# A change to a kernel

A Trainium2 kernel in Tile. Each change is traced through the code before it is run; then its result is given, and at the end why.

## The inputs

From the reference program:

~~~python
kernel_name = 'mk_adj_preln_d2_adj_512_bb5bd6'
~~~

The reference program's inputs, by name, type and shape:

~~~text
x: float32 [64, 256, 512]
adj: float32 [64, 256, 256]
L0_gnn_Wq_w: float32 [512, 512]
L0_gnn_Wq_b: float32 [512]
L0_gnn_Wk_w: float32 [512, 512]
L0_gnn_Wk_b: float32 [512]
L0_gnn_Wv_w: float32 [512, 512]
L0_gnn_Wv_b: float32 [512]
L1_gnn_W: float32 [512, 512]
L1_gnn_b: float32 [512]
~~~

## The kernel

This version passes the check below.

~~~python
from contextlib import ExitStack
import concourse.bass as bass
import concourse.tile as tile
from concourse import mybir
from concourse.bass import ts
from concourse.masks import make_identity
from concourse._compat import with_exitstack
F32 = mybir.dt.float32
AF = mybir.ActivationFunctionType
ALU = mybir.AluOpType
AX = mybir.AxisListType
@with_exitstack
def kernel_body(
    ctx: ExitStack,
    tc: tile.TileContext,
    x: bass.AP,
    adj: bass.AP,
    wq: bass.AP,
    bq: bass.AP,
    wk: bass.AP,
    bk: bass.AP,
    wv: bass.AP,
    bv: bass.AP,
    w1: bass.AP,
    b1: bass.AP,
    out: bass.AP,
):
    nc = tc.nc
    P = 128
    B, N, D = x.shape
    G = 2
    NP = B // G
    NB = N // P
    Q = 32
    NQ = P // Q
    TB = G * NB
    NT = G * N
    DC = D // P
    HD = D // 2
    EPS = 1e-5
    A11, A12, A22, S1, S2, S3, S4 = range(7)
    const = ctx.enter_context(tc.tile_pool(name="const", bufs=1))
    xp = ctx.enter_context(tc.tile_pool(name="xp", bufs=2))
    hp = ctx.enter_context(tc.tile_pool(name="hp", bufs=3))
    ap = ctx.enter_context(tc.tile_pool(name="ap", bufs=2))
    p1 = ctx.enter_context(tc.tile_pool(name="p1", bufs=1))
    p2 = ctx.enter_context(tc.tile_pool(name="p2", bufs=2))
    sm = ctx.enter_context(tc.tile_pool(name="sm", bufs=4))
    dr = ctx.enter_context(tc.tile_pool(name="dr", bufs=2, space=bass.MemoryType.DRAM))
    ps_m = ctx.enter_context(tc.tile_pool(name="ps_m", bufs=6, space=bass.MemoryType.PSUM))
    ps_k = ctx.enter_context(tc.tile_pool(name="ps_k", bufs=1, space=bass.MemoryType.PSUM))
    x_tiles, a_tiles, q_tiles = {}, {}, {}
    sub, add, mult = ALU.subtract, ALU.add, ALU.mult
    def of_graph(tile_, g):
        return tile_.rearrange("p (nb g) k -> p g nb k", g=G)[:, g]
    def in_dram(t, p, g):
        return t[G * p + g].rearrange("(nb p) k -> p nb k", p=P)
    def load_x(p):
        x_tiles[p] = xp.tile([P, TB, D], F32, tag="x", name=f"x_{p}")
        for g in range(G):
            nc.sync.dma_start(of_graph(x_tiles[p], g), in_dram(x, p, g))
    feats = {}
    def load_features(p):
        feats[p] = hp.tile([P, TB, D], F32, tag="h", name=f"h_a{p}")
        for g in range(G):
            nc.sync.dma_start(of_graph(feats[p], g), in_dram(x, p, g))
    def load_a(p):
        a_tiles[p] = ap.tile([P, TB, N], F32, tag="a", name=f"a_{p}")
        for g in range(G):
            nc.sync.dma_start(of_graph(a_tiles[p], g), in_dram(adj, p, g))
    def load_blocks(p):
        q_tiles[p] = p1.tile([P, NB, G * N // Q, Q], F32, tag="aq", name=f"aq_{p}")
        blocks = adj[G * p : G * p + G].rearrange(
            "g (j c) (kt i r) -> i c kt (g j) r", c=Q, i=NQ, r=Q
        )
        for i in range(NQ):
            nc.sync.dma_start(q_tiles[p][i * Q : (i + 1) * Q], blocks[i])
    wk_rows = p1.tile([P, DC, D], F32, tag="gT", name="wk_rows")
    wq_w1 = p1.tile([P, 7, 2, HD], F32, tag="yS", name="wq_w1")
    wq_rows = wq_w1[:, 0:DC].rearrange("p c h d -> p c (h d)")
    w1_21 = wq_w1[:, DC]
    wv_blocks = p2.tile([P, DC, D], F32, tag="hT", name="wv_blocks")
    w1_set = const.tile([P, 7, 2, HD], F32, tag="w1", name="w1_set")
    b_qk = const.tile([P, 2, DC], F32, tag="b_qk", name="b_qk")
    bqT, bkT = b_qk[:, 0], b_qk[:, 1]
    b1_all = const.tile([P, D], F32, tag="b1", name="b1_all")
    nc.gpsimd.dma_start(bqT, bq.rearrange("(c p) -> p c", p=P))
    nc.gpsimd.dma_start(bkT, bk.rearrange("(c p) -> p c", p=P))
    for first, count, half in ((0, 2, 0), (2, 2, 0), (0, 4, 1)):
        rows, cols = slice(first * P, (first + count) * P), ts(half, HD)
        for eng, tile_, w in ((nc.sync, wk_rows, wk), (nc.scalar, wq_rows, wq)):
            eng.dma_start(
                tile_[:, first : first + count, cols],
                w[rows, cols].rearrange("(c p) d -> p c d", p=P),
            )
    load_features(0)
    load_a(0)
    load_features(1)
    wv_view = wv.rearrange("(j c) (dc i r) -> i c dc j r", c=Q, i=NQ, r=Q)
    for i in range(NQ):
        nc.sync.dma_start(
            wv_blocks[i * Q : (i + 1) * Q].rearrange("p dc (j r) -> p dc j r", r=Q), wv_view[i]
        )
    load_a(1)
    def load_the_rest():
        load_features(2)
        w1_view = w1.rearrange("(j t p) (i f) -> i j p t f", p=P, t=2, f=HD)
        nc.sync.dma_start(w1_set[:, A11], w1_view[0, 0])
        nc.sync.dma_start(w1_set[:, A12], w1_view[0, 1])
        nc.sync.dma_start(w1_21, w1_view[1, 0])
        nc.sync.dma_start(w1_set[:, A22], w1_view[1, 1])
        load_blocks(0)
        load_x(0)
        spread_degrees(0)
        load_x(1)
        nc.sync.dma_start(b1_all, b1.partition_broadcast(P))
    ones_sq = const.tile([P, P], F32, tag="ones_sq", name="ones_sq")
    nc.vector.memset(ones_sq, 1.0)
    ident = const.tile([P, P], F32, tag="ident", name="ident")
    make_identity(nc, ident)
    minus_half = const.tile([P, TB], F32, tag="mhalf", name="minus_half")
    nc.gpsimd.memset(minus_half, -0.5)
    m_set = const.tile([P, 7, 2, HD], F32, tag="m", name="m_set")
    v_set = const.tile([P, 7, 2, HD], F32, tag="wv", name="v_set")
    gb = const.tile([P, DC], F32, tag="gb", name="gb")
    c_all = ps_k.tile([P, D], F32, tag="c", name="c_all")
    b1_row = ps_k.tile([P, D], F32, tag="b1_row", name="b1_row")
    s0 = const.tile([P, 1], F32, tag="s0", name="s0")
    def weight_steps(w, w21, eng=nc.vector):
        return [
            lambda: eng.tensor_tensor(w[:, S1], w21, w[:, A22], add),
            lambda: eng.tensor_tensor(w[:, S2], w[:, S1], w[:, A11], sub),
            lambda: eng.tensor_tensor(w[:, S3], w[:, A11], w21, sub),
            lambda: eng.tensor_tensor(w[:, S4], w[:, A12], w[:, S2], sub),
        ]
    def weight_sums(w, w21, eng=nc.vector):
        for step in weight_steps(w, w21, eng):
            step()
    def one_by_one(steps, last):
        for step in steps:
            with tc.issue_after(last):
                last = step().ins
        return last
    def half_of(w, w21, i, j):
        return w21 if (i, j) == (1, 0) else w[:, (A11, A12, None, A22)[2 * i + j]]
    def run_in():
        pm = ps_m.tile([P, P], F32, tag="pm", name="pm_run_in")
        for _ in range(10):
            in_order(pm, ones_sq, ones_sq, start=True, stop=True)
    def merge_query_key(behind_rows, behind_turns):
        m21 = p1.tile([P, 2, HD], F32, tag="A1", name="m21")
        for half, dcs in ((0, (0, 1)), (1, (0, 1)), (0, (2, 3)), (1, (2, 3))):
            pm = {
                dc: ps_m.tile([P, HD], F32, tag="pm", name=f"pm_mT_{dc}_{half}") for dc in dcs
            }
            for ocs in ((0, 1), (2, 3)):
                for dc in dcs:
                    for oc in ocs:
                        in_order(
                            pm[dc],
                            wq_rows[:, oc, ts(dc, P)],
                            wk_rows[:, oc, ts(half, HD)],
                            start=oc == 0,
                            stop=oc == DC - 1,
                        )
            for dc in dcs:
                to = half_of(m_set, m21, half, dc // 2)[:, dc % 2, :]
                if dc < 2 or half == 0:
                    with tc.issue_after(behind_rows):
                        behind_rows = nc.scalar.copy(to, pm[dc]).ins
                else:
                    with tc.issue_after(behind_turns):
                        behind_turns = nc.vector.tensor_copy(to, pm[dc]).ins
        return weight_steps(m_set, m21), behind_rows, behind_turns
    def weighted_rows(w, b, three, one):
        more = p1.tile([P, DC - 1, D], F32, tag=three, name=f"wr_{three}")
        acc = p1.tile([P, D], F32, tag=one, name=f"wr_{one}")
        parts_ = [acc] + [more[:, i] for i in range(DC - 1)]
        for oc in range(DC):
            last = nc.scalar.mul(parts_[oc], w[:, oc, :], b[:, oc : oc + 1])
        for oc in range(1, DC):
            added = nc.gpsimd.tensor_tensor(acc, acc, parts_[oc], add)
        return acc, last.ins, added.ins
    def bias_products():
        bb = const.tile([P, DC], F32, tag="bb", name="bb")
        nc.vector.tensor_tensor(bb, bqT, bkT, mult)
        bs = const.tile([P, 1], F32, tag="bs", name="bs")
        nc.vector.tensor_reduce(bs, bb, AX.X, add)
        return bs, *weighted_rows(wk_rows, bqT, "vS", "A0")
    def bias_terms(bs, g_rows):
        pc = ps_m.tile([P, DC + 1], F32, tag="pm", name="pc_gb")
        for dc in range(DC):
            in_order(
                pc[:, dc : dc + 1], g_rows[:, ts(dc, P)], ones_sq[:, 0:1], start=True, stop=True
            )
        in_order(pc[:, DC : DC + 1], ones_sq, bs, start=True, stop=True)
        nc.vector.tensor_copy(gb, pc[:, 0:DC])
        nc.vector.tensor_copy(s0, pc[:, DC : DC + 1])
    def query_row(c_rows):
        in_order(c_all, ones_sq, c_rows, start=True, stop=True)
    v21 = p1.tile([P, 2, HD], F32, tag="U3", name="v21")
    def value_weight_steps():
        return [
            lambda half=half, dc=dc: nc.vector.transpose(
                half_of(v_set, v21, half, dc // 2)[:, dc % 2, :], wv_blocks[:, dc, ts(half, HD)]
            )
            for half in range(2)
            for dc in range(DC)
        ]
    norms, deg, ds, terms, blocks, hTs, parts, second, sides = ({} for _ in range(9))
    flats, gTs, query_parts, weights, row_sums, turned, wTs, weight_parts, value_parts, aTs = (
        {} for _ in range(10)
    )
    measured, offsets = [], []
    last_product = [None]
    def in_order(*args, **kwargs):
        with tc.issue_after(last_product[0]) if last_product[0] else ExitStack():
            last_product[0] = nc.tensor.matmul(*args, **kwargs).ins
    def inverse_root(src, plus, name, tag="ir_r"):
        s = sm.tile([P, TB], F32, tag="ir_s", name=f"irs_{name}")
        nc.gpsimd.tensor_scalar(s, src, plus, None, add)
        r = sm.tile([P, TB], F32, tag=tag, name=f"irr_{name}")
        nc.gpsimd.tensor_tensor(r, s, minus_half, ALU.pow)
        return r
    def scale_offset(xt, name, order, scale=None):
        mv = sm.tile([P, TB, 2], F32, tag="mv", name=f"mv_{name}")
        for t in order:
            st = sm.tile([P, 6], F32, tag="st", name=f"st_{name}_{t}")
            nc.vector.bn_stats(st, xt[:, t, :])
            last = nc.vector.bn_aggr(mv[:, t, :], st)
        measured.append(last.ins)
        rd = inverse_root(mv[:, :, 1], EPS, name)
        if scale is not None:
            rs = sm.tile([P, TB], F32, tag="rs", name=f"rs_{name}")
            nc.gpsimd.tensor_tensor(rs, rd, scale, mult)
            rd = rs
        nm = sm.tile([P, TB], F32, tag="nm", name=f"nm_{name}")
        nc.gpsimd.tensor_scalar(nm, mv[:, :, 0], -1.0, None, mult)
        nb = sm.tile([P, TB], F32, tag="nb", name=f"nb_{name}")
        offsets.append(nc.gpsimd.tensor_tensor(nb, nm, rd, mult).ins)
        return rd, nb
    def normed(h, xt, rd, nb):
        for t in range(TB):
            nc.scalar.activation(
                h[:, t, :],
                xt[:, t, :],
                AF.Relu,
                bias=nb[:, t : t + 1],
                scale=rd[:, t : t + 1],
            )
    def measure(p):
        norms[p] = scale_offset(feats[p], f"a{p}", range(TB))
    def norm_features(p):
        normed(feats[p], feats[p], *norms[p])
    def measure_again(p):
        norms[p] = scale_offset(x_tiles[p], f"b{p}", (2, 3, 0, 1), deg[p][0])
    def claim(p):
        second[p] = hp.tile([P, TB, D], F32, tag="h", name=f"h_b{p}")
    def second_norm(p):
        normed(second[p], x_tiles[p], *norms[p])
    def degrees(p):
        sums = sm.tile([P, TB], F32, tag="deg", name=f"deg_{p}")
        measured.append(nc.vector.tensor_reduce(sums, a_tiles[p], AX.X, add).ins)
        d = inverse_root(sums, 1.0, f"d{p}", "d")
        flats[p] = dr.tile([NT], F32, tag="drow", name=f"dflat_{p}")
        nc.sync.dma_start(flats[p].rearrange("(t p) -> p t", p=P), d)
        deg[p] = d, None
    def spread_degrees(p):
        row = p1.tile([P, NT], F32, tag="drow", name=f"drow_{p}")
        nc.sync.dma_start(row, flats[p].partition_broadcast(P))
        deg[p] = deg[p][0], row
    def weigh_degrees(p):
        a, (d, row) = a_tiles[p], deg[p]
        s = sm.tile([P, TB], F32, tag="s", name=f"s_{p}")
        scratch = p1.tile([P, N], F32, tag="ad", name=f"ad_{p}")
        row_of = row.rearrange("p (nb g q) -> p g nb q", g=G, q=P)
        for t in range(TB):
            nc.vector.scalar_tensor_tensor(
                scratch.rearrange("p (nb q) -> p nb q", q=P),
                a[:, t, :].rearrange("p (nb q) -> p nb q", q=P),
                1.0,
                row_of[:, t % G],
                mult,
                mult,
                accum_out=s[:, t : t + 1],
            )
        nc.vector.tensor_tensor(s, s, d, add)
        ds[p] = sm.tile([P, TB], F32, tag="ds", name=f"ds_{p}")
        nc.vector.tensor_tensor(ds[p], s, d, mult)
    def add_graph_bias(p):
        xt = x_tiles[p]
        for t in range(TB):
            nc.vector.scalar_tensor_tensor(
                xt[:, t, :], b1_row, ds[p][:, t : t + 1], xt[:, t, :], mult, add
            )
    def find_terms(p):
        acc = sm.tile([P, TB], F32, tag="ka", name=f"ka_{p}")
        scratch = p1.tile([P, D], F32, tag="gS", name=f"hc_{p}")
        for t in range(TB):
            nc.vector.scalar_tensor_tensor(
                scratch, feats[p][:, t, :], 1.0, c_all, mult, mult, accum_out=acc[:, t : t + 1]
            )
        terms[p] = sm.tile([P, TB], F32, tag="ks", name=f"ks_{p}")
        nc.vector.tensor_scalar(terms[p], acc, s0[:, 0:1], None, add)
    def turn_blocks(p):
        blocks[p] = p1.tile([P, TB, D], F32, tag="hq", name=f"hq_{p}")
        for t in range(TB):
            nc.vector.transpose(blocks[p][:, t, :], feats[p][:, t, :])
    def transpose_features(p):
        hTs[p] = p2.tile([P, DC, NT], F32, tag="hT", name=f"hT_{p}")
        for t in range(TB):
            pt = ps_m.tile([P, DC, P], F32, tag="pm", name=f"pt_h_{p}_{t}")
            for dc in range(DC):
                with tc.issue_after(last_product[0]):
                    turn = nc.tensor.transpose(pt[:, dc, :], feats[p][:, t, ts(dc, P)], ident)
                    last_product[0] = turn.ins
            nc.scalar.copy(hTs[p][:, :, ts(t, P)], pt)
    def move(p, first, last, eng=None):
        if first == 0:
            hTs[p] = p2.tile([P, DC, NT], F32, tag="hT", name=f"hT_{p}")
        src = blocks[p].rearrange("p t (dc j c) -> p j dc t c", j=NQ, c=Q)
        dst = hTs[p].rearrange("p dc (t i c) -> p i dc t c", i=NQ, c=Q)
        for n in range(first, last):
            i, j = n // NQ, n % NQ
            copy = eng.tensor_copy if eng else nc.scalar.copy
            copy(dst[j * Q : (j + 1) * Q, i], src[i * Q : (i + 1) * Q, j])
    def left_sums(eng, parts_, s):
        a11, a12, a21, a22 = parts_
        s1, s2, s4 = (s[:, i] for i in range(3))
        eng.tensor_tensor(s1, a21, a22, add)
        eng.tensor_tensor(s2, s1, a11, sub)
        eng.tensor_tensor(a21, a11, a21, sub)
        last = eng.tensor_tensor(s4, a12, s2, sub)
        if eng is nc.gpsimd:
            read(last)
        return a11, a12, a22, s1, s2, a21, s4
    def right_steps(eng, parts_, t):
        b11, b12, b21, b22 = parts_
        t1, t2, t4 = (t[:, i] for i in range(3))
        return (b11, b21, b22, t1, t2, b12, t4), [
            lambda: eng.tensor_tensor(t1, b12, b11, sub),
            lambda: eng.tensor_tensor(t2, b22, t1, sub),
            lambda: eng.tensor_tensor(b12, b22, b12, sub),
            lambda: eng.tensor_tensor(t4, b21, t2, sub),
        ]
    def right_sums(eng, parts_, t):
        named, steps = right_steps(eng, parts_, t)
        for step in steps:
            last = step()
        if eng is nc.gpsimd:
            read(last)
        return named
    def halves(tile_):
        return [tile_[:, 2 * i : 2 * i + 2, ts(n, N)] for i in range(2) for n in range(2)]
    def feature_steps(p):
        hS = p1.tile([P, 3, 2, N], F32, tag="hS", name=f"hS_{p}")
        parts[p], steps = right_steps(nc.vector if p < 2 else nc.gpsimd, halves(hTs[p]), hS)
        return steps
    def find_feature_sums(p):
        for step in feature_steps(p):
            last = step()
        if p >= 2:
            read(last)
    def find_query_sums(p):
        gS = p1.tile([P, 3, 2, N], F32, tag="gS", name=f"gS_{p}")
        a11, a21, a12, a22 = halves(gTs[p])
        query_parts[p] = left_sums(nc.vector, (a11, a12, a21, a22), gS)
    def scale_weights(p, eng=None):
        rs = sm.tile([P, TB], F32, tag="rsum", name=f"rsum_{p}")
        nc.vector.reciprocal(rs, row_sums[p])
        for t in range(TB):
            row = weights[p][:, t // G, t % G]
            if eng:
                eng.tensor_scalar(row, row, rs[:, t : t + 1], None, mult)
            else:
                nc.scalar.mul(row, row, rs[:, t : t + 1])
    def turn_weights(p):
        turned[p] = p1.tile([P, NB, G, NB, P], F32, tag="gS", name=f"eq_{p}")
        for qb in range(NB):
            nc.vector.transpose(
                turned[p][:, qb].rearrange("p g kb k -> p (g kb k)"),
                weights[p][:, qb].rearrange("p g kb k -> p (g kb k)"),
            )
    def move_weights(p, first, last, eng=None):
        if first == 0:
            wTs[p] = p1.tile([P, NB, G, NB, P], F32, tag="wT", name=f"wT_{p}")
        src = turned[p].rearrange("p qb g kb (j c) -> p j (qb g kb) c", c=Q)
        dst = wTs[p].rearrange("p qb g kb (i c) -> p i (qb g kb) c", c=Q)
        for n in range(first, last):
            i, j = n // NQ, n % NQ
            copy = eng.tensor_copy if eng else nc.scalar.copy
            copy(dst[j * Q : (j + 1) * Q, i], src[i * Q : (i + 1) * Q, j])
    def find_weight_sums(p):
        wS = p1.tile([P, 3, G, P], F32, tag="wS", name=f"wS_{p}")
        quarters = [wTs[p][:, qb, :, kb, :] for qb in range(NB) for kb in range(NB)]
        weight_parts[p] = left_sums(nc.gpsimd, quarters, wS)
    def find_value_sums(p):
        b11, b21, b22, t1, t2, t3, t4 = value_parts[p]
        nc.gpsimd.tensor_tensor(t2, b22, t1, sub)
        read(nc.gpsimd.tensor_tensor(t4, b21, t2, sub))
    last_sums = []
    def turn_adjacency(p):
        if p < NP - 1:
            aTs[p] = p1.tile([P, NB, G, N], F32, tag="aT", name=f"aT_{p}")
        else:
            place = p2.tile([P, DC, NT], F32, tag="hT", name=f"aT_{p}")
            aTs[p] = place[:, 0:NB].rearrange("p nb (g q) -> p nb g q", g=G)
            last_sums.append(place[:, NB:DC].rearrange("p c (t g k) -> p (c t) g k", g=G, k=P))
        for kt in range(NB):
            nc.vector.transpose(
                aTs[p][:, kt].rearrange("p g q -> p (g q)"),
                q_tiles[p][:, kt].rearrange("p j r -> p (j r)"),
            )
        if p + 1 < NP:
            load_blocks(p + 1)
    def add_selves(p):
        aT = aTs[p]
        for kt in (1, 0):
            diag = aT[:, kt, :, ts(kt, P)]
            nc.gpsimd.tensor_tensor(
                diag, diag, ident.unsqueeze(1).broadcast_to([P, G, P]), add
            )
    def find_adjacency_sums(p, selves=True):
        aT = aTs[p]
        if selves:
            add_selves(p)
        if p < NP - 1:
            aS = p1.tile([P, 3, G, P], F32, tag="aS", name=f"aS_{p}")
        else:
            aS = last_sums[0]
        quarters = [aT[:, j, :, ts(i, P)] for j in range(2) for i in range(2)]
        sides[p] = right_sums(nc.gpsimd, quarters, aS)
    def find_node_sums(p):
        h = second[p]
        hbS = p1.tile([P, 3, G, HD], F32, tag="hbS", name=f"hbS_{p}")
        a11, a12, a21, a22 = (
            h[:, j * G : j * G + G, ts(i, HD)] for i in range(2) for j in range(2)
        )
        eng = nc.gpsimd if p < NP - 2 else nc.vector
        second[p] = left_sums(eng, (a11, a12, a21, a22), hbS)
    def add_value_bias(p):
        nc.gpsimd.dma_start(
            x_tiles[p],
            bv.partition_broadcast(P).unsqueeze(1).broadcast_to([P, TB, D]),
            accum_op=add,
        )
    v = const.tile([P, TB, D], F32, tag="v", name="v")
    last_read = {}
    def read(ins):
        last_read[ins.ins.engine] = ins.ins
        return ins
    def temp(tag, name):
        return p1.tile([P, 2, HD], F32, tag=tag, name=f"{tag}_{name}")
    def products(name, shape, left_of, right_of, inner):
        banks = {}
        def product(bank, left, right, start=False):
            if start:
                banks[bank] = ps_m.tile(shape, F32, tag="pm", name=f"pm_{name}_{bank}")
            for r in range(2):
                for k in range(inner):
                    in_order(
                        banks[bank][:, r],
                        left_of(left, r, k),
                        right_of(right, r, k),
                        start=start and r == 0 and k == 0,
                        stop=r == 1 and k == inner - 1,
                        skip_group_check=True,
                    )
            return banks[bank]
        return product
    def query_stage(p):
        b11, b21, b22, t1, t2, t3, t4 = parts[p]
        gT = p1.tile([P, DC, NT], F32, tag="gT", name=f"gT_{p}")
        gTs[p] = gT
        product = products(
            f"g_{p}",
            [P, 2, HD],
            lambda w, r, k: m_set[:, w, k, ts(r, P)],
            lambda part, r, k: part[:, k, :],
            2,
        )
        a, u2, u3 = (temp(tag, f"g{p}") for tag in ("A1", "U2", "U3"))
        pm = {}
        def bias(i, r):
            return gb[:, 2 * i + r : 2 * i + r + 1]
        def block(i, n):
            return gT[:, 2 * i : 2 * i + 2, ts(n, N)]
        def corner(i, n, bank, more):
            for r in range(2):
                read(
                    nc.vector.scalar_tensor_tensor(
                        block(i, n)[:, r, :], bank[:, r, :], bias(i, r), more[:, r, :], add, add
                    )
                )
        def p_1():
            pm["chain"] = product(0, A11, b11, True)
            read(nc.scalar.copy(a, pm["chain"]))
        def p_5():
            pm["rest"] = product(2, S1, t1, True)
        def p_6():
            product(0, S2, t2)
            read(nc.scalar.copy(u2, pm["chain"]))
        def p_2():
            corner(0, 0, product(1, A12, b21, True), a)
        def p_7():
            product(0, S3, t3)
            read(nc.scalar.copy(u3, pm["chain"]))
            corner(1, 1, pm["rest"], u3)
        def p_4():
            product(0, A22, t4)
            for r in range(2):
                read(
                    nc.scalar.activation(
                        block(1, 0)[:, r, :], pm["chain"][:, r, :], AF.Identity, bias=bias(1, r)
                    )
                )
        def p_3():
            product(2, S4, b22)
            corner(0, 1, pm["rest"], u2)
        return {1: p_1, 2: p_2, 3: p_3, 4: p_4, 5: p_5, 6: p_6, 7: p_7}
    def value_stage(p):
        b11, b21, b22, t1, t2, t3, t4 = parts[p]
        product = products(
            f"v_{p}",
            [P, 2, HD],
            lambda part, r, k: part[:, k, ts(r, P)],
            lambda w, r, k: v_set[:, w, k, :],
            2,
        )
        pm, t = {}, {}
        vS = p1.tile([P, 3, G, HD], F32, tag="vS", name=f"vS_{p}")
        def block(i, n):
            return v[:, 2 * n : 2 * n + 2, ts(i, HD)]
        value_parts[p] = (
            *(block(0, 0), block(0, 1), block(1, 1)), *(vS[:, 0], vS[:, 1], block(1, 0), vS[:, 2])
        )
        def p_1():
            pm["chain"] = product(0, b11, A11, True)
            t["a"] = temp("A0", f"v{p}")
            read(nc.scalar.copy(t["a"], pm["chain"]))
        def p_5():
            pm["rest"] = product(2, t1, S1, True)
        def p_6():
            product(0, t2, S2)
            t["u2"] = temp("U2", f"v{p}")
            read(nc.scalar.copy(t["u2"], pm["chain"]))
        def p_2():
            side = product(1, b21, A12, True)
            read(nc.vector.tensor_tensor(block(0, 0), side, t["a"], add))
        def p_7():
            product(0, t3, S3)
            u3 = temp("A1", f"v{p}")
            read(nc.scalar.copy(u3, pm["chain"]))
            read(nc.vector.tensor_tensor(block(1, 1), pm["rest"], u3, add))
        def p_4():
            product(0, t4, A22)
            read(nc.vector.tensor_tensor(vS[:, 0], pm["chain"], block(0, 0), sub))
            read(nc.vector.tensor_tensor(block(1, 0), block(1, 1), pm["chain"], sub))
        def p_3():
            product(2, b22, S4)
            read(nc.vector.tensor_tensor(block(0, 1), pm["rest"], t["u2"], add))
        return {1: p_1, 2: p_2, 3: p_3, 4: p_4, 5: p_5, 6: p_6, 7: p_7}
    def score_stage(p):
        a11, a12, a22, s1, s2, s3, s4 = query_parts[p]
        b11, b21, b22, t1, t2, t3, t4 = parts[p]
        e = p1.tile([P, NB, G, NB, P], F32, tag="e", name=f"e_{p}")
        sums = sm.tile([P, TB], F32, tag="esum", name=f"esum_{p}")
        weights[p], row_sums[p] = e, sums
        product = products(
            f"s_{p}",
            [P, G, P],
            lambda part, g, k: part[:, k, ts(g, P)],
            lambda part, g, k: part[:, k, ts(g, P)],
            2,
        )
        pm = {}
        def block(qb, kb):
            return e[:, qb, :, kb, :]
        first, u2, u3, c22 = block(0, 0), block(0, 1), block(1, 0), block(1, 1)
        def exponentials(qb, kb, scores):
            for g in range(G):
                t = qb * G + g
                read(
                    nc.scalar.activation(
                        block(qb, kb)[:, g], scores[:, g], AF.Exp, bias=terms[p][:, t : t + 1]
                    )
                )
        def mask(qb):
            for g in range(G):
                t = qb * G + g
                row = e[:, qb, g].rearrange("p kb k -> p (kb k)")
                read(
                    nc.vector.scalar_tensor_tensor(
                        row, row, 1.0, a_tiles[p][:, t, :], mult, mult, accum_out=sums[:, t : t + 1]
                    )
                )
        def p_1():
            pm[0] = product(0, a11, b11, True)
            read(nc.scalar.copy(first, pm[0]))
        def p_6():
            pm[1] = product(1, s2, t2, True)
            read(nc.vector.tensor_tensor(u2, pm[1], first, add))
        def p_5():
            pm[2] = product(2, s1, t1, True)
        def p_7():
            product(1, s3, t3)
            read(nc.vector.tensor_tensor(u3, pm[1], first, add))
            read(nc.vector.tensor_tensor(c22, pm[2], u3, add))
        def p_2():
            product(0, a12, b21)
            exponentials(0, 0, pm[0])
            exponentials(1, 1, c22)
        def p_4():
            pm[3] = product(3, a22, t4, True)
            read(nc.vector.tensor_tensor(u3, pm[3], u3, add))
            exponentials(1, 0, u3)
        def p_3():
            product(2, s4, b22)
            read(nc.vector.tensor_tensor(u2, pm[2], u2, add))
            exponentials(0, 1, u2)
            mask(1)
            mask(0)
        return {1: p_1, 2: p_2, 3: p_3, 4: p_4, 5: p_5, 6: p_6, 7: p_7}
    def output_stage(p):
        a11, a12, a22, s1, s2, s3, s4 = weight_parts[p]
        b11, b21, b22, t1, t2, t3, t4 = value_parts[p]
        xt = x_tiles[p]
        product = products(
            f"o_{p}",
            [P, G, HD],
            lambda part, g, k: part[:, g, :],
            lambda part, g, k: part[:, g, :],
            1,
        )
        pm = {}
        def block(n, i):
            return xt[:, n * G : n * G + G, ts(i, HD)]
        def into(n, i, bank):
            read(nc.vector.tensor_tensor(block(n, i), bank, block(n, i), add))
        def by_way_of(tag, n, i):
            more = temp(tag, f"o{p}")
            read(nc.scalar.copy(more, pm["chain"]))
            eng = nc.gpsimd if p < NP - 1 else nc.vector
            read(eng.tensor_tensor(block(n, i), block(n, i), more, add))
        def p_1():
            pm["chain"] = product(0, a11, b11, True)
            by_way_of("A0", 0, 0)
        def p_5():
            pm["rest"] = product(2, s1, t1, True)
            into(1, 1, pm["rest"])
        def p_6():
            product(0, s2, t2)
            by_way_of("A1", 0, 1)
        def p_2():
            into(0, 0, product(1, a12, b21, True))
        def p_7():
            product(0, s3, t3)
            by_way_of("U3" if p < NP - 1 else "U2", 1, 1)
        def p_4():
            product(0, a22, t4)
            into(1, 0, pm["chain"])
        def p_3():
            product(2, s4, b22)
            into(0, 1, pm["rest"])
        return {1: p_1, 2: p_2, 3: p_3, 4: p_4, 5: p_5, 6: p_6, 7: p_7}
    def neighbour_stages(p):
        xt, d = x_tiles[p], deg[p][0]
        a11, a12, a22, s1, s2, s3, s4 = second[p]
        c11, c21, c22, u1, u2, u3, u4 = sides[p]
        yS = p1.tile([P, 7, 2, N], F32, tag="yS", name=f"yS_{p}")
        b11, b21, b22, t1, t2, t3, t4 = (yS[:, i] for i in range(7))
        pm, t = {}, {}
        l_banks = {}
        def gather(bank, left, right, start=False):
            if start:
                l_banks[bank] = ps_m.tile([P, 2, G, P], F32, tag="pm", name=f"pm_l_{p}_{bank}")
            for fi in range(2):
                for g in range(G):
                    in_order(
                        l_banks[bank][:, fi, g, :],
                        left[:, g, ts(fi, P)],
                        right[:, g, :],
                        start=start and fi == 0 and g == 0,
                        stop=fi == 1 and g == 1,
                        skip_group_check=True,
                    )
            return l_banks[bank].rearrange("p f g i -> p f (g i)")
        product = products(
            f"w_{p}",
            [P, 2, HD],
            lambda part, r, k: part[:, k, ts(r, P)],
            lambda w, r, k: w1_set[:, w, k, :],
            2,
        )
        def block(i, n):
            return xt[:, n * G : n * G + G, ts(i, HD)]
        def factor(n, r):
            return d[:, n * G + r : n * G + r + 1]
        def into(i, n, bank):
            for r in range(G):
                to = block(i, n)[:, r, :]
                read(
                    nc.vector.scalar_tensor_tensor(
                        to, bank[:, r, :], factor(n, r), to, mult, add
                    )
                )
        def by_way_of(tag, i, n):
            more = temp(tag, f"w{p}")
            for r in range(G):
                read(nc.scalar.mul(more[:, r, :], pm["w"][:, r, :], factor(n, r)))
            read(nc.gpsimd.tensor_tensor(block(i, n), block(i, n), more, add))
        def l_1():
            pm["l"] = gather(0, a11, c11, True)
            read(nc.scalar.copy(b11, pm["l"]))
        def l_2():
            side = gather(1, a12, c21, True)
            read(nc.vector.tensor_tensor(b11, side, b11, add))
        def l_6():
            gather(0, s2, u2)
            t["part"] = temp("U3", f"l{p}")
            read(nc.vector.tensor_tensor(t["part"], pm["l"], b11, sub))
        def l_5():
            pm["rest"] = gather(2, s1, u1, True)
        def l_7():
            gather(0, s3, u3)
            three = temp("A0", f"l{p}")
            read(nc.scalar.copy(three, pm["l"]))
            read(nc.vector.tensor_tensor(b22, pm["rest"], three, add))
            read(nc.gpsimd.tensor_tensor(t2, b22, t["part"], sub))
        def l_4():
            gather(0, a22, u4)
            read(nc.scalar.copy(b21, pm["l"]))
        def l_3():
            gather(2, s4, c22)
            read(nc.vector.tensor_tensor(t2, t2, pm["rest"], sub))
            read(nc.vector.tensor_tensor(t1, pm["rest"], t["part"], add))
            read(nc.gpsimd.tensor_tensor(t3, t2, b11, sub))
            read(nc.gpsimd.tensor_tensor(t4, b21, t2, sub))
        def w_1():
            pm["w"] = product(0, b11, A11, True)
            by_way_of("A1", 0, 0)
        def w_2():
            into(0, 0, product(1, b21, A12, True))
        def w_6():
            product(0, t2, S2)
            by_way_of("U2", 0, 1)
        def w_5():
            pm["w_rest"] = product(2, t1, S1, True)
            into(1, 1, pm["w_rest"])
        def w_7():
            product(0, t3, S3)
            by_way_of("U3", 1, 1)
        def w_3():
            product(2, b22, S4)
            into(0, 1, pm["w_rest"])
        def w_4():
            product(0, t4, A22)
            into(1, 0, pm["w"])
        return (
            {1: l_1, 2: l_2, 3: l_3, 4: l_4, 5: l_5, 6: l_6, 7: l_7},
            {1: w_1, 2: w_2, 3: w_3, 4: w_4, 5: w_5, 6: w_6, 7: w_7},
        )
    def store(p):
        xt = x_tiles[p]
        if p < NP - 1:
            for g in range(G):
                nc.sync.dma_start(in_dram(out, p, g), of_graph(xt, g))
            return
        for i, n in ((0, 0), (1, 1), (0, 1), (1, 0)):
            for g in range(G):
                nc.sync.dma_start(
                    out[G * p + g, n * P : (n + 1) * P, ts(i, HD)], xt[:, n * G + g, ts(i, HD)]
                )
    def run(order, stages, work=None):
        begun = {}
        for token in order.split():
            letter, number = token[0], int(token[1])
            if letter not in begun:
                made = stages[letter]()
                if letter in "lwLW":
                    pair = "lw" if letter in "lw" else "LW"
                    begun[pair[0]], begun[pair[1]] = made
                else:
                    begun[letter] = made
            begun[letter][number]()
            todo = [c for c in (work or {}).get(token, ()) if c[1] < NP]
            if todo:
                with ExitStack() as behind:
                    for ins in last_read.values():
                        behind.enter_context(tc.issue_after(ins))
                    for call, p, *more in todo:
                        call(p, *more)
    def later(stage, p):
        return lambda: stage(p)
    def around(p):
        neighbours = later(neighbour_stages, p)
        return {
            "g": later(query_stage, p + 1),
            "o": later(output_stage, p),
            "v": later(value_stage, p + 1),
            "s": later(score_stage, p + 1),
            "l": neighbours,
            "w": neighbours,
        }
    def work_around(p):
        work = {
            "g1": [(move_weights, p, 8, 16)],
            "g6": [(find_weight_sums, p), (move, p + 2, 0, 4), (claim, p), (load_features, p + 3)],
            "g7": [(move, p + 2, 4, 6)],
            "o5": [(weigh_degrees, p + 1)],
            "o6": [(move, p + 2, 6, 10), (find_terms, p + 2)],
            "o7": [(move, p + 2, 10, 12), (degrees, p + 2), (add_value_bias, p + 1)],
            "v1": [(move, p + 2, 12, 16)],
            "o3": [(find_adjacency_sums, p), (measure_again, p)],
            "v5": [(find_query_sums, p + 1)],
            "v7": [(second_norm, p), (find_node_sums, p)],
            "v3": [(find_value_sums, p + 1)],
            "s3": [(spread_degrees, p + 2), (load_a, p + 3)],
            "l7": [(measure, p + 3)],
            "l4": [(scale_weights, p + 1)],
            "l3": [(find_feature_sums, p + 2)],
            "w2": [(turn_weights, p + 1)],
            "w6": [(norm_features, p + 3)],
            "w5": [(turn_adjacency, p + 1)],
            "w7": [(move_weights, p + 1, 0, 8)],
            "w3": [(turn_blocks, p + 3)],
            "w4": [(add_graph_bias, p), (store, p), (load_x, p + 2)],
        }
        if p == 0:
            work["g6"] = [(find_weight_sums, 0), (claim, 0), (load_features, 3)]
            work["g7"] = []
            work["o5"] = []
            work["o6"] = [(norm_features, 2), (find_terms, 1), (turn_blocks, 2)]
            work["o7"] = [
                (move, 2, 0, 2),
                (degrees, 2),
                (add_value_bias, 1),
            ]
            work["v1"] = [(move, 2, 2, 7)]
            work["v6"] = [(move, 2, 7, 11)]
            work["v7"] = [(move, 2, 11, 16)] + work["v7"]
            work["o3"] = [(add_selves, 0), (measure_again, 0), (find_adjacency_sums, 0, False)]
            work["l6"] = [(weigh_degrees, 1), (spread_degrees, 2), (load_a, 3)]
            work["s3"] = []
        if p == 1:
            work["g2"] = [(find_terms, 2)]
        return work
    run_in()
    bs, g_rows, last_act, last_pool = bias_products()
    with tc.issue_after(last_pool):
        measure(0)
    first_offsets = offsets[-1]
    with tc.issue_after(measured[-1]), tc.issue_after(first_offsets):
        degrees(0)
    with tc.issue_after(measured[-1]), tc.issue_after(last_pool):
        measure(1)
    last_dve = measured[-1]
    m_steps, last_act, last_dve = merge_query_key(last_act, last_dve)
    with tc.issue_after(last_act), tc.issue_after(first_offsets):
        c_rows, last_act, last_pool = weighted_rows(wq_rows, bkT, "hbS", "U2")
    load_the_rest()
    with tc.issue_after(last_act):
        norm_features(0)
        transpose_features(0)
    h_steps = feature_steps(0)
    last_dve = one_by_one(
        m_steps[:3] + h_steps[:3] + [m_steps[3], h_steps[3]]
        + value_weight_steps(),
        last_dve,
    )
    behind = ExitStack()
    behind.enter_context(tc.issue_after(last_dve))
    run(
        "g1 g5 g6 g2 g7 v1 g4 g3 v5 v6 s1 s6 s5 s7 s2 s4 s3 v7 v2 v4 v3",
        {
            "g": later(query_stage, 0),
            "v": later(value_stage, 0),
            "s": later(score_stage, 0),
        },
        {
            "g1": [(norm_features, 1)],
            "g6": [(lambda p: bias_terms(bs, g_rows), 0)],
            "g2": [(lambda p: query_row(c_rows), 0), (lambda p: weight_sums(v_set, v21), 0)],
            "g7": [(find_terms, 0)],
            "g3": [(find_query_sums, 0), (turn_blocks, 1), (degrees, 1)],
            "v5": [(move, 1, 0, 6, nc.gpsimd)],
            "v6": [(move, 1, 6, 8)],
            "s1": [(move, 1, 8, 12), (lambda p: weight_sums(w1_set, w1_21, nc.gpsimd), 0)],
            "s3": [(scale_weights, 0, nc.vector), (turn_weights, 0), (load_a, 2)],
            "v7": [(move, 1, 12, 16), (find_feature_sums, 1), (add_value_bias, 0)],
            "v2": [(move_weights, 0, 0, 8)],
            "v3": [
                (turn_adjacency, 0),
                (weigh_degrees, 0),
                (spread_degrees, 1),
                (measure, 2),
                (find_value_sums, 0),
                (lambda p: nc.scalar.copy(b1_row, b1_all), 0),
            ],
        },
    )
    behind.close()
    for p in range(NP - 2):
        run(
            "g1 g5 g6 g2 g7 o1 o5 g4 o6 g3 o2 o7 v1 o4 o3 v5 v6 v2 v7 s1 s6 v4 s5 v3 s7 "
            "l1 s2 l2 s4 l6 s3 l5 l7 w1 l4 l3 w2 w6 w5 w7 w3 w4",
            around(p),
            work_around(p),
        )
    p = NP - 2
    ends = later(neighbour_stages, NP - 1)
    run(
        "g1 g5 g6 g2 g7 o1 o5 g4 o6 g3 o2 o7 v1 o4 o3 v5 v6 s1 s6 s5 s7 s2 s4 s3 v7 v2 v4 v3 "
        "l1 l2 l6 l5 l7 O1 l4 O5 l3 O6 O2 O7 O3 O4 w1 w2 w6 w5 w7 w3 L1 w4 "
        "L2 L6 L5 L7 W1 L4 L3 W2 W6 W5 W7 W3 W4",
        {**around(p), "O": later(output_stage, NP - 1), "L": ends, "W": ends},
        {
            "g1": [(move_weights, p, 8, 16)],
            "g6": [(find_weight_sums, p)],
            "o5": [(weigh_degrees, p + 1), (turn_adjacency, p + 1)],
            "o7": [(add_value_bias, p + 1)],
            "o3": [(find_adjacency_sums, p), (find_query_sums, p + 1)],
            "s1": [(find_adjacency_sums, p + 1)],
            "s6": [(measure_again, p)],
            "s3": [(scale_weights, p + 1, nc.vector), (turn_weights, p + 1)],
            "v7": [
                (claim, p),
                (second_norm, p),
                (find_node_sums, p),
                (move_weights, p + 1, 0, 8, nc.gpsimd),
            ],
            "v3": [(move_weights, p + 1, 8, 12)],
            "l1": [
                (move_weights, p + 1, 12, 16),
                (find_weight_sums, p + 1),
                (find_value_sums, p + 1),
            ],
            "l3": [(add_graph_bias, p)],
            "O4": [(measure_again, p + 1)],
            "w6": [(claim, p + 1), (second_norm, p + 1), (find_node_sums, p + 1)],
            "w4": [(store, p)],
            "L7": [(add_graph_bias, p + 1)],
            "W4": [(store, p + 1)],
        },
    )
_INS = [
    "x",
    "adj",
    "L0_gnn_Wq_w",
    "L0_gnn_Wq_b",
    "L0_gnn_Wk_w",
    "L0_gnn_Wk_b",
    "L0_gnn_Wv_w",
    "L0_gnn_Wv_b",
    "L1_gnn_W",
    "L1_gnn_b",
]
_OUTS = [((64, 256, 512), "float32")]
def kernel(**inputs):
    import numpy as _np
    import concourse.bacc as _bacc
    import concourse.tile as _tile
    from concourse import mybir as _mybir
    from concourse.bass_utils import run_bass_kernel_spmd as _run
    nc = _bacc.Bacc("TRN2", target_bir_lowering=False, num_devices=1)
    arrays, args = {}, []
    for name in _INS:
        a = _np.ascontiguousarray(inputs[name])
        arrays[f"in_{name}_dram"] = a
        args.append(nc.dram_tensor(f"in_{name}_dram", a.shape, _mybir.dt.from_np(a.dtype), kind="ExternalInput").ap())
    for i, (shape, dtype) in enumerate(_OUTS):
        dt = _mybir.dt.from_np(_np.dtype(dtype))
        args.append(nc.dram_tensor(f"out_{i}_dram", shape, dt, kind="ExternalOutput").ap())
    with _tile.TileContext(nc) as tc:
        kernel_body(tc, *args)
    r = _run(nc, [arrays], core_ids=[0])
    got = tuple(r.results[0][f"out_{i}_dram"] for i in range(len(_OUTS)))
    return got[0]
~~~

## The check

Each version is built for the chip and then run in the instruction-level simulator with its race detector on. The run must end, and the outputs must be finite and agree with the reference within bounds. A version can fail by a data race, a semaphore race, a deadlock, NaN or inf, wrong values, a read of memory that it has not written, or a refusal by the build. The simulator fills memory that was never written with NaN and refuses most reads of bytes that still belong to an earlier tile. Tile gives a tile its slot at its first write; tiles of one tag take their slots in the order in which the code first writes them, while other ready work may be reordered; a deadlock over slots is found when the kernel is built. The race detector takes semaphore waits and drains, with what follows from them, as order. Queue order serves between TensorE's matmuls and transposes, except in the row-tile case below; on another engine it does not order a compute instruction's write after an earlier compute instruction's read, whatever the distance. It also counts as data races, when nothing orders them, two engines on one PSUM bank and 32-partition quadrant, reads included; two matmuls from different row tiles of one tiling mode into one bank and quadrant; and two Pool instructions in which different Q7 cores both read or both write the same 16 partitions, the cores being counted from each operand's start partition. A wait on an engine's compute instruction covers its earlier compute instructions. Most reads of SBUF or PSUM bytes last written under another tensor's name are refused, padding included.

## Change 1, to the kernel above

~~~diff
--- before.py
+++ after.py
@@ -101,14 +101,14 @@
         nc.sync.dma_start(
             wv_blocks[i * Q : (i + 1) * Q].rearrange("p dc (j r) -> p dc j r", r=Q), wv_view[i]
         )
-    load_a(1)
     def load_the_rest():
-        load_features(2)
         w1_view = w1.rearrange("(j t p) (i f) -> i j p t f", p=P, t=2, f=HD)
         nc.sync.dma_start(w1_set[:, A11], w1_view[0, 0])
         nc.sync.dma_start(w1_set[:, A12], w1_view[0, 1])
         nc.sync.dma_start(w1_21, w1_view[1, 0])
         nc.sync.dma_start(w1_set[:, A22], w1_view[1, 1])
+        load_a(1)
+        load_features(2)
         load_blocks(0)
         load_x(0)
         spread_degrees(0)
@@ -172,12 +172,13 @@
                     with tc.issue_after(behind_turns):
                         behind_turns = nc.vector.tensor_copy(to, pm[dc]).ins
         return weight_steps(m_set, m21), behind_rows, behind_turns
-    def weighted_rows(w, b, three, one):
+    def weighted_rows(w, b, three, one, behind=None):
         more = p1.tile([P, DC - 1, D], F32, tag=three, name=f"wr_{three}")
         acc = p1.tile([P, D], F32, tag=one, name=f"wr_{one}")
         parts_ = [acc] + [more[:, i] for i in range(DC - 1)]
         for oc in range(DC):
-            last = nc.scalar.mul(parts_[oc], w[:, oc, :], b[:, oc : oc + 1])
+            with tc.issue_after(behind) if behind else ExitStack():
+                last = nc.scalar.mul(parts_[oc], w[:, oc, :], b[:, oc : oc + 1])
         for oc in range(1, DC):
             added = nc.gpsimd.tensor_tensor(acc, acc, parts_[oc], add)
         return acc, last.ins, added.ins
@@ -198,7 +199,7 @@
         nc.vector.tensor_copy(s0, pc[:, DC : DC + 1])
     def query_row(c_rows):
         in_order(c_all, ones_sq, c_rows, start=True, stop=True)
-    v21 = p1.tile([P, 2, HD], F32, tag="U3", name="v21")
+    v21 = p1.tile([P, 2, HD], F32, tag="wS", name="v21")
     def value_weight_steps():
         return [
             lambda half=half, dc=dc: nc.vector.transpose(
@@ -430,6 +431,9 @@
             aS = last_sums[0]
         quarters = [aT[:, j, :, ts(i, P)] for j in range(2) for i in range(2)]
         sides[p] = right_sums(nc.gpsimd, quarters, aS)
+    def adjacency_sums_behind(p):
+        with tc.issue_after(offsets[-1]):
+            find_adjacency_sums(p, False)
     def find_node_sums(p):
         h = second[p]
         hbS = p1.tile([P, 3, G, HD], F32, tag="hbS", name=f"hbS_{p}")
@@ -839,7 +843,7 @@
             work["v1"] = [(move, 2, 2, 7)]
             work["v6"] = [(move, 2, 7, 11)]
             work["v7"] = [(move, 2, 11, 16)] + work["v7"]
-            work["o3"] = [(add_selves, 0), (measure_again, 0), (find_adjacency_sums, 0, False)]
+            work["o3"] = [(add_selves, 0), (measure_again, 0), (adjacency_sums_behind, 0)]
             work["l6"] = [(weigh_degrees, 1), (spread_degrees, 2), (load_a, 3)]
             work["s3"] = []
         if p == 1:
@@ -850,14 +854,13 @@
     with tc.issue_after(last_pool):
         measure(0)
     first_offsets = offsets[-1]
-    with tc.issue_after(measured[-1]), tc.issue_after(first_offsets):
+    with tc.issue_after(first_offsets):
+        c_rows, turned_rows, last_pool = weighted_rows(wq_rows, bkT, "hbS", "U2", last_act)
+    with tc.issue_after(measured[-1]), tc.issue_after(last_pool):
         degrees(0)
-    with tc.issue_after(measured[-1]), tc.issue_after(last_pool):
-        measure(1)
-    last_dve = measured[-1]
-    m_steps, last_act, last_dve = merge_query_key(last_act, last_dve)
-    with tc.issue_after(last_act), tc.issue_after(first_offsets):
-        c_rows, last_act, last_pool = weighted_rows(wq_rows, bkT, "hbS", "U2")
+        with tc.issue_after(measured[-1]):
+            measure(1)
+    m_steps, last_act, last_dve = merge_query_key(turned_rows, measured[-1])
     load_the_rest()
     with tc.issue_after(last_act):
         norm_features(0)
@@ -868,6 +871,9 @@
         + value_weight_steps(),
         last_dve,
     )
+    v_steps = weight_steps(v_set, v21)
+    with tc.issue_after(offsets[-1]):
+        weight_sums(w1_set, w1_21, nc.gpsimd)
     behind = ExitStack()
     behind.enter_context(tc.issue_after(last_dve))
     run(
@@ -880,12 +886,12 @@
         {
             "g1": [(norm_features, 1)],
             "g6": [(lambda p: bias_terms(bs, g_rows), 0)],
-            "g2": [(lambda p: query_row(c_rows), 0), (lambda p: weight_sums(v_set, v21), 0)],
+            "g2": [(lambda p: query_row(c_rows), 0), (degrees, 1), (lambda p: [s() for s in v_steps[:2]], 0)],
             "g7": [(find_terms, 0)],
-            "g3": [(find_query_sums, 0), (turn_blocks, 1), (degrees, 1)],
+            "g3": [(find_query_sums, 0), (turn_blocks, 1), (lambda p: [s() for s in v_steps[2:]], 0)],
             "v5": [(move, 1, 0, 6, nc.gpsimd)],
             "v6": [(move, 1, 6, 8)],
-            "s1": [(move, 1, 8, 12), (lambda p: weight_sums(w1_set, w1_21, nc.gpsimd), 0)],
+            "s1": [(move, 1, 8, 12)],
             "s3": [(scale_weights, 0, nc.vector), (turn_weights, 0), (load_a, 2)],
             "v7": [(move, 1, 12, 16), (find_feature_sums, 1), (add_value_bias, 0)],
             "v2": [(move_weights, 0, 0, 8)],
~~~

### Trace

1. Hunks in order.
 - `load_a(1)` and `load_features(2)` move inside `load_the_rest`, after the four w1 loads (tags "a" and "h", sync queue).
 - `weighted_rows` gains `behind=None`, an issue edge on its ACT multiplies.
 - `v21` moves from p1 tag "U3" to "wS".
 - `adjacency_sums_behind` is new and is used at "o3" for p = 0.
 - The preamble now forms `c_rows` (tags "hbS", "U2") before `degrees(0)`, `measure(1)` and the merge.
 - `v_steps` is created, and the Pool `weight_sums(w1_set, ...)` moves from "s1" to before the first `run`.
 - "g2" gets `degrees(1)` and two v steps; "g3" gets the other two and loses `degrees(1)`.

2. Moved loads. The readers of `a_tiles[1]` are `degrees(1)` at "g2" and later `mask` and `weigh_degrees(1)`. `load_the_rest()` is called before `run`, so the write is traced first and the dictionary key exists. Pool `ap` has bufs=2, and a_0 and a_1 take its two slots with no predecessor. a_2 is loaded at "s3", after `mask` for p = 0 and before `weigh_degrees(0)` at "v3". That wait for a_0's release involves a DVE reader that does not need a_2, and its place is not altered. Tag "h" gets h_a0, h_a1, h_a2 in that same order, within 3 slots. `measure(1)` reads feats[1], still loaded by `load_features(1)` earlier.

3. Could the sync queue wedge? `degrees(0)` puts the store of `flats[0]` on sync before `load_the_rest`. It needs `d`, a Pool result now placed behind `last_pool`, the last add of the wq rows. Those adds need ACT multiplies of `wq_rows` and `bkT`, loaded by scalar and gpsimd DMAs that are traced at the top. Nothing in that chain needs a load from `load_the_rest`: no w1, a_1 or blocks. Even a strict in-order sync queue makes progress. `spread_degrees(0)` still finds `flats[0]` and `deg[0]`, since `degrees(0)` precedes it in the code.

4. The `behind` parameter. `with tc.issue_after(behind) if behind else ExitStack():` parses as one conditional context; `in_order` tests an instruction in the same form. The first call passes none; the second passes `last_act`, the returned `last.ins` of the wk multiplies, an ACT instruction already traced. The surrounding `issue_after(first_offsets)` touches only Pool, where the three adds go behind measure(0)'s `nb`. That `nb` is behind the wk adds. The Pool chain reads: wk adds, measure(0), wq adds, degrees(0), measure(1). On ACT: wk multiplies, wq multiplies, merge copies (`behind_rows` = `turned_rows`). DVE: measure(0), degrees(0) reduce, measure(1), merge turns behind `measured[-1]`. Each edge points backwards in trace order, so there is no cycle.

5. Is an early `c_rows` overwritten before its use? Its acc holds the sole slot of tag "U2", and its reader is `query_row` at "g2". The next tile of that tag is U2_g0, written by the ACT copy in `p_6`, which is traced before `query_row`. That copy must wait for a matmul traced later. The matmul follows g6, `bias_terms` and g2's products on PE. g2 uses bank 1, not the chain bank, while g7 is the first to need the chain copied. `bias_terms` needs pc_gb, one of six ps_m slots: chain, rest, pc_gb and bank 1 total four, beside slots the merge and transposes give back. The `issue_after` on `last_read` binds only instructions on that engine, so PE is not held by the ACT copy. PE therefore reaches `query_row`, frees U2, and the copy runs. The hbS partials die at the Pool adds, long before hbS_0.

6. Does `v21` fit "wS", and is the order sound? v21 is 2·256·4 = 2048 bytes; wS_0 is 3·2·128·4 = 3072 bytes, so the slot does not grow. The first write of v21 is in `value_weight_steps`; wS_0 is first written by `find_weight_sums` (0) at "g6" of around(0), a whole run later. The last reads of v21 are in the steps at "g3". Tag "U3" now starts with U3_g0, written at "g7". Under the old tag this copy would have waited on S3 at "g3", while g4 on the chain bank needs that copy; the retag removes that dependency. This one is closed by `tag="wS"`.

7. Are the v sums there before their products? `v_steps[:2]` at "g2" are S1 = v21 + A22 and S2 = S1 − A11. `v_steps[2:]` at "g3" are S3 = A11 − v21 and S4 = A12 − S2. The order is g2 g7 v1 g4 g3 v5 v6 … v7 v2 v4 v3. v1 reads A11 only; v5 reads S1, v6 S2, v7 S3, v3 S4. Every read is traced after its write. The lambdas take p, and the 0 in each tuple passes `c[1] < NP`. `weight_steps` only returns closures, so building `v_steps` before the run emits nothing.

8. Early Pool sums of w1. `w1_set` A11, A12, A22 and `w1_21` are written by sync DMAs in `load_the_rest`, traced before `weight_sums`. `w1_21` is index 4 of `wq_w1`, apart from wq_rows at 0:4. S1 through S4 of w1_set have no earlier reader. All operands are SBUF on all 128 partitions from start 0, legal for Pool, with each Q7 core on its own partitions. The dependences S1→S2→S4 receive Tile's waits. The neighbour on Pool is now measure(1)'s `nb`, which touches small tiles. The yS slot is released earlier than before.

9. `degrees(1)` at "g2". Its small tiles (deg, ir_s, d; four slots each) keep the order: irs_a0, irs_d0, irs_a1, irs_d1. Its DVE reduce is behind g2's corner and may idle on a_1's load, which needs no later DVE work. The reader of flats_1 at "v3" comes later.

10. `adjacency_sums_behind(0)`. When called, `offsets[-1]` is the `nb` that `measure_again(0)` just appended, a Pool instruction. That needs bn_stats of x_0 after output stage 0, whose Pool additions in `by_way_of` are traced earlier. None of these needs `sides[0]`. `add_selves(0)` still runs before, so diagonals are added once, and `selves=False` prevents a second addition. aS_0 and `sides[0]` exist before `l_1`.

11. Weighing. No tile grows, each new edge points backwards, and every read has its writer earlier under the same name. The riskiest access is the late read of v21 at "g3", after U3 is needed; the "wS" tag closes it. The next is the U2 hand-over, which PE resolves by `query_row`. What remains is the scheduler's slot handling with shifted priorities. The forecast is that the check passes.

Verdict before the run: it passes the check (chance of passing: 88 in 100).

### Result

The version passed the check. It also gave the right result on a Trainium2 chip.

## Why change 1 passed

A near version deadlocked:

~~~text
DeadlockException: Deadlock detected!
Tile U3_g0_337 (needed by I-388, InstTensorCopy from kernel.py::511) is waiting for a slot of tag 'U3' of pool 'p1' (bufs=1); all of that tag's slots are held by v21_126.
Tile a_2_516 (needed by I-517, InstDMACopy from kernel.py::70) is waiting for a slot of tag 'a' of pool 'ap' (bufs=2); all of that tag's slots are held by a_0_101, a_1_264.
Tile aq_1_565 (needed by I-566, InstDMACopy from kernel.py::77) is waiting for a slot of tag 'aq' of pool 'p1' (bufs=1); all of that tag's slots are held by aq_0_270.
[cut]
~~~

From that version to this one:

~~~diff
--- before.py
+++ after.py
@@ -200,5 +200,5 @@
     def query_row(c_rows):
         in_order(c_all, ones_sq, c_rows, start=True, stop=True)
-    v21 = p1.tile([P, 2, HD], F32, tag="U3", name="v21")
+    v21 = p1.tile([P, 2, HD], F32, tag="wS", name="v21")
     def value_weight_steps():
         return [
~~~

The place most easily broken is the hand-over of v21's slot, because this change delays the last reads of v21 to "g3" through `v_steps[2:]`. Tag "U3" in `p1` has one slot, and `u3` of `query_stage` is first written at "g7" by `read(nc.scalar.copy(u3, pm["chain"]))`.

With `tag="U3"` that copy waits for v21's release, hence for S3 = A11 − v21. The work at "g3" is issued on VectorE behind `corner(0, 1, pm["rest"], u2)`, which needs the g3 matmuls. `in_order` puts those behind g4, and g4 accumulates into the chain bank that the copy must read first. The loop closes.

The near version's message shows its head: U3_g0_337 waits, and v21_126 holds the slot. The waits of a_2_516 and aq_1_565 are likely consequences, since their slots are freed by later work.

`tag="wS"` breaks the loop: wS_0 is not written until `find_weight_sums` at "g6" of the next run, after all v steps. The kernel before the change kept "U3" safely because the whole `weight_sums(v_set, v21)` stood at "g2", before "g7".

The deciding rule, a slot given at first write in code order, comes from the stated check; the single slot is `bufs=1` of `p1`, which the message also prints.

The trace in hindsight. The forecast was right. Step 6 decided it: it named the U3 copy at "g7", the S3 read at "g3" and g4's need of the chain bank, which is the cycle whose head the near version's message reports. Recounted, v21 is 2·256·4 = 2048 bytes and wS_0 is 3·2·128·4 = 3072 bytes. The four `ps_m` banks of step 5 also hold.

Step 1 is wrong on one point: `load_features(2)` already stood in `load_the_rest` and only moves down within it; `load_a(1)` alone moves in. 

The pass settles the doubt left in step 11 about slot handling with shifted priorities, and step 5's U2 hand-over through `query_row`. No step rested on left-out lines.

To carry over. When the last reads of a borrowed single-slot tile are moved later, find the next first write of its tag, and check that the moved reads do not depend, through engine order or a PSUM bank, on that write.
